# A change to a kernel

A Trainium2 kernel in raw Bass. Each change is traced through the code before it is run; then its result is given, and at the end why.

## The inputs

From the reference program:

~~~python
kernel_name = 'mk_adaln_d1_jaxref_r4_70e246'
_drawn_inputs = setup_inputs
def setup_inputs(seed: int=0):
    np.random.seed(seed)
    _w = jnp.asarray
    def _L0_attn_setup():
        import jax, jax.numpy as jnp
        import numpy as np
        N_HEADS = 16
        D_MODEL = 256
        SEQ_LEN = 512
        BATCH = 4
        key = jax.random.key(seed)
        k1, k2, k3 = jax.random.split(key, 3)
        std = 1.0 / np.sqrt(D_MODEL)
        x = jax.random.normal(k1, (BATCH, SEQ_LEN, D_MODEL), dtype=jnp.float32)
        w_qkv = std * jax.random.normal(k2, (D_MODEL, 3 * D_MODEL), dtype=jnp.float32)
        w_o = std * jax.random.normal(k3, (D_MODEL, D_MODEL), dtype=jnp.float32)
        return {'x': x, 'w_qkv': w_qkv, 'w_o': w_o}
    _L0_attn_in = _L0_attn_setup()
    def _L0_ffn_setup():
        import jax, jax.numpy as jnp
        import numpy as np
        N_EXPERTS = 8
        TOP_K = 2
        D_MODEL = 256
        HIDDEN = 1024
        ROUTED_H = 256
        BATCH, SEQ = (2, 1024)
        key = jax.random.key(seed)
        ks = jax.random.split(key, 8)
        std = 0.02
        return {'x': jax.random.normal(ks[0], (BATCH, SEQ, D_MODEL), dtype=jnp.float32), 'w12': std * jax.random.normal(ks[1], (N_EXPERTS, 2 * ROUTED_H, D_MODEL), dtype=jnp.float32), 'w3': std * jax.random.normal(ks[2], (N_EXPERTS, D_MODEL, ROUTED_H), dtype=jnp.float32), 'shared_w1': std * jax.random.normal(ks[3], (HIDDEN, D_MODEL), dtype=jnp.float32), 'shared_w2': std * jax.random.normal(ks[4], (HIDDEN, D_MODEL), dtype=jnp.float32), 'shared_w3': std * jax.random.normal(ks[5], (D_MODEL, HIDDEN), dtype=jnp.float32), 'router_w': std * jax.random.normal(ks[6], (N_EXPERTS, D_MODEL), dtype=jnp.float32), 'expert_bias': jnp.zeros((N_EXPERTS,), dtype=jnp.float32)}
    _L0_ffn_in = _L0_ffn_setup()
    _L0_c = _w((lambda *s: np.random.randn(*s).astype(np.float32) * 0.05)(8, 256))
    _L0_wmod = _w((lambda *s: np.random.randn(*s).astype(np.float32) * 0.05)(256, 6 * 256) * 256 ** (-0.5))
    _d = {'L0_attn_x': _L0_attn_in['x'], 'L0_attn_w_qkv': _L0_attn_in['w_qkv'], 'L0_attn_w_o': _L0_attn_in['w_o'], 'L0_ffn_w12': _L0_ffn_in['w12'], 'L0_ffn_w3': _L0_ffn_in['w3'], 'L0_ffn_shared_w1': _L0_ffn_in['shared_w1'], 'L0_ffn_shared_w2': _L0_ffn_in['shared_w2'], 'L0_ffn_shared_w3': _L0_ffn_in['shared_w3'], 'L0_ffn_router_w': _L0_ffn_in['router_w'], 'L0_ffn_expert_bias': _L0_ffn_in['expert_bias'], 'L0_c': _L0_c, 'L0_wmod': _L0_wmod}
    _x0 = _d['L0_attn_x']
    _d['L0_attn_x'] = jax.random.normal(jax.random.fold_in(jax.random.key(seed), 1), (8, 1024, 256), dtype=_x0.dtype)
    del _x0
    return _d
def setup_inputs(seed=0):
    import zlib
    import numpy as np
    out = dict(_drawn_inputs(seed))
    spreads = {'L0_ffn_expert_bias': (0.0, 0.8)}
    factors = {'L0_ffn_w12': 8.0,
     'L0_ffn_w3': 8.0,
     'L0_ffn_shared_w1': 6.794,
     'L0_ffn_shared_w2': 6.728,
     'L0_ffn_shared_w3': 6.709,
     'L0_ffn_router_w': 8.0}
    for name, (base, spread) in spreads.items():
        noise = np.random.default_rng([zlib.crc32(name.encode()), seed]).standard_normal(out[name].shape)
        drawn = base * np.exp(spread * noise) if base else spread * noise
        out[name] = jnp.asarray(drawn.astype(out[name].dtype))
    for name, factor in factors.items():
        out[name] = (out[name] * factor).astype(out[name].dtype)
    return out
~~~

## The kernel

This version passes the check below. Parts that the changes do not touch are left out, as marked.

~~~python
from contextlib import ExitStack
import concourse.bass as bass
from concourse import mybir
ALU = mybir.AluOpType
ACT = mybir.ActivationFunctionType
AX = mybir.AxisListType
F32 = mybir.dt.float32
U32 = mybir.dt.uint32
I32 = mybir.dt.int32
BF16 = mybir.dt.bfloat16
F16 = mybir.dt.float16
P = 128
B, T, D = 8, 1024, 256
NH, HD = 16, 16
NT, NF = T // P, D // P
GH = 4
NG = NH // GH
VW = HD + 1
NE, RH, SH = 8, 256, 1024
# ... lines 20 to 29 left out
ROW_HALF = 64
PAIRS = GH // 2
# ... lines 32 to 56 left out
TOPK = 2
ROWS = 256
RT = ROWS // P
ROUND = (B - 1, 1)
LIST = tuple(n * T + ROWS for n in ROUND)
LISTS = (0, NE * LIST[0] + ROWS)
LIST_ROWS = LISTS[1] + NE * LIST[1] + ROWS
TILES = tuple((n * T * TOPK + NE * (ROWS - 1)) // ROWS for n in ROUND)
ALL_TILES = sum(TILES)
# ... lines 66 to 71 stand in the diff
UPS = 2 * NS * 2
DOWNS = NT
# ... lines 74 to 96 left out
for t, kind, *at in TAIL:
    if kind == "up":
        TAIL_AT.setdefault(t + 1, []).append(("hid", at[0]))
    elif kind == "place":
        for n in range(4):
# ... lines 102 to 109 stand in the diff
END_AT = [
    [("fetch", 4), ("fetch", 5), ("fetch", 6), ("fetch", 7)],
# ... lines 112 to 122 left out
END_STEPS = 56
# ... lines 124 to 134 left out
def tile_step(i):
    return [("xr", i + 2)] * (i + 2 < ALL_TILES) + [("tup", i + 1)] * (i + 1 < ALL_TILES) + [("ty", i)] + [("tlo", i + 1)] * (i + 1 < ALL_TILES)
# ... lines 137 to 156 left out
        for table in tables:
# ... lines 158 to 204 left out
BUFFERS = 3
BUSY = {"scores": 5, "values": 7, "max": 8, "up": 4, "down": 10, "op": 30, "ot": 17, "ln": 16, "router": 25, "turn": 17, "qk": 34, "v": 37,
        "turn_out": 4, "max_turn": 8, "rank": 4, "count": 1, "xr": 11, "tup": 32, "ty": 15}
READ = {"scores": 13, "max": 15, "up": 26, "down": 7, "op": 15, "ot": 12, "ln": 15, "router": 22, "turn": 14, "qk": 26, "v": 16,
        "max_turn": 14, "rank": 6, "count": 4, "xr": 18, "tup": 18, "ty": 9}
# ... lines 210 to 216 left out
    now, free, owner, took, after = 0, [0] * BUFFERS, list(was), {}, {}
    closed = set(was)
    for kind, *at in WORK[v]:
        for of, reader in READER.items():
# ... lines 221 to 224 left out
        if kind in RINGED and use not in took:
# ... lines 226 to 233 left out
        if kind in RINGED and kind not in READER and (kind not in PARTS_OF or at[1] == PARTS_OF[kind] - 1):
# ... lines 235 to 245 left out
DVE_LOOP = 102
DVE_LAST = 113
# ... lines 248 to 259 stand in the diff
        def psum(name, shape, dt):
            return ctx.enter_context(nc.psum_tensor(name, shape, dt))
        def sem(name):
            return ctx.enter_context(nc.semaphore(name))
        arena = sb("arena", [P, 2 * NG * PAIRS * T + RING * 2 * GH * QC], F16)
# ... lines 265 to 298 left out
        desc = sb("desc", [P, NE], F32)
# ... lines 300 to 313 left out
        table = sb("table", [P, 2, ALL_TILES], I32)
        table_e = sb("table_e", [P, ALL_TILES], F32)
# ... lines 316 to 322 stand in the diff
        qk_stack = arena[:, 0:2 * NG * PAIRS * T].rearrange("p (g m i n) -> p g m i n", g=NG, m=2, i=PAIRS)
        q_stack, k_stack = qk_stack[:, :, 0, :, :], qk_stack[:, :, 1, :, :]
        flat = arena[:, 2 * NG * PAIRS * T:].bitcast(F32)
# ... lines 326 to 328 left out
        row_ids = rows16[:, :, ID_AT:RW].bitcast(I32)
        rows32 = rows16[:, :, :].rearrange("p t n -> p (t n)").bitcast(F32).rearrange("p (t n) -> p t n", t=NT)
        pad_rows = rows32[:, 0:RT, :]
# ... lines 332 to 348 left out
        tile_scores = [x[:, :, SCORE_AT:ID_AT].bitcast(F32) for x in tile_in]
        tile_ids = [x[:, :, ID_AT:RW].bitcast(U32) for x in tile_in]
        table_tmp = [in_feat1, in_feat1[:, RT * RW:]]
        in_parts = parts[:, :, :, :].rearrange("p s a n -> p (s a n)")
        tile_feat = [in_parts[:, c * 4 * ROWS:(c + 1) * 4 * ROWS].rearrange("p (a f n) -> p a f n", a=2, f=NF) for c in range(2)]
        tile_hot = [in_parts[0:2 * B, (8 + c) * ROWS:(9 + c) * ROWS] for c in range(4)]
        late = flat[:, RING // 2 * GH * QC:]
        tile_silu = [late[:, c * 2 * ROWS:(c + 1) * 2 * ROWS] for c in range(2)]
        tile_out = [late[:, (2 + c) * 2 * ROWS:(3 + c) * 2 * ROWS].rearrange("p (t d) -> p t d", d=D) for c in range(2)]
        tile_hidden = [late[:, (4 + c) * 2 * ROWS:(5 + c) * 2 * ROWS].bitcast(F16).rearrange("p (a h n) -> p a h n", a=2, h=2) for c in range(2)]
        tile_scale = [late[:, (6 + c) * 2 * ROWS:(7 + c) * 2 * ROWS] for c in range(2)]
        small = in_feat1[:, RT * RW + 512:]
        tile_sel = [small[:, c * RT * NE:(c + 1) * RT * NE].rearrange("p (t e) -> p t e", e=NE) for c in range(2)]
        tile_gate = [small[:, 64 + c * RT:64 + (c + 1) * RT] for c in range(4)]
        tile_id = [small[:, 128 + c * RT:128 + (c + 1) * RT].bitcast(U32) for c in range(4)]
        bank = [psum(f"bank{i}", [P, 1024], F32) for i in range(BUFFERS)]
        pv = psum("pv", [P, 512], F32)
        misc = psum("misc", [P, 512], F32)
        attended = [pv, misc]
        bank_b = [x[:, :].bitcast(F16) for x in bank]
        weights_in, pool_set, gates_stored = sem("weights_in"), sem("pool_set"), sem("gates_stored")
# ... lines 370 to 376 left out
        gates_in, gb_row_in, part_done = sem("gates_in"), sem("gb_row_in"), sem("part_done")
# ... lines 378 to 391 left out
        router_full, score_ready, chosen_ready = sem("router_full"), sem("score_ready"), sem("chosen_ready")
        rank_full, slots_ready, carried, count_full = sem("rank_full"), sem("slots_ready"), sem("carried"), sem("count_full")
        listed_done = sem("listed_done")
        up_full, silu_ready, hidden_ready = sem("up_full"), sem("silu_ready"), sem("hidden_ready")
        hidden_high, hidden_low = sem("hidden_high"), sem("hidden_low")
        down_full, out_scaled, out_ready = sem("down_full"), sem("out_scaled"), sem("out_ready")
        gb_in = sem("gb_in")
        pads_made, pads_out, table_ready, experts_in = sem("pads_made"), sem("pads_out"), sem("table_ready"), sem("experts_in")
        rows_in = [sem(f"rows_in{c}") for c in range(2)]
        tile_turned, tile_taken = sem("tile_turned"), sem("tile_taken")
        gate_step, gate_ready, id_ready = sem("gate_step"), sem("gate_ready"), sem("id_ready")
# ... lines 403 to 409 stand in the diff
        def past(count):
            return not isinstance(count, int) or count > 0
# ... lines 412 to 422 left out
            return f * DOWNS + (k + 1)
        def at_half(f, h):
# ... lines 425 to 433 stand in the diff
        def buffer_b(v, use):
            return bank_b[USES[v][use]]
        TILE_BANK = {"xr": 0, "tup": 1, "ty": 2}
        @block.sync
        def _(sp):
            def load_x1(hb):
                sp.dma_start(rows[:, :, :], x_v[bass.ds(hb, 1)].rearrange("o p t d -> (o p) t d")).then_inc(x1_in, 16)
            def load_x(b, h):
                t = slice(4 * h, 4 * h + 4)
                sp.dma_start(x_sb[:, t, :], x_v[bass.ds(b, 1)].rearrange("o p t d -> (o p) t d")[:, t, :]).then_inc(x_in[h], 16)
# ... lines 444 to 449 left out
            def stack(hb, g):
                sp.wait_ge(part_low, at_group(hb, g))
                for i in range(len(Q_PART)):
                    for s in range(2):
                        to, of = slice(ROW_HALF * s + HD * i, ROW_HALF * s + HD * i + HD), HD * PAIRS * s
# ... lines 455 to 461 left out
            def list_rows(row, n=ROWS):
                return list_dram[bass.ds(row, n), :].rearrange("(t p) d -> p t d", p=P)
            def fetch(e):
                g = ((e + 1) * 2 * UW - 1) // (2 * PAIRS * T)
                sp.wait_ge(exp_done, at_unit(B - 1, min(g, NG - 1) * GROUP + GROUP - 1))
                sp.wait_ge(expert_stored[e % 2], 16 * (e // 2 + 1))
                if g >= NG:
# ... lines 469 to 480 stand in the diff
                for kind, *at in WORK[v]:
                    if kind == "qk":
# ... lines 483 to 499 left out
                    elif kind == "store":
                        h = at[0]
                        sp.wait_ge(out_ready, at_down(f, 4 * h + 3))
                        apart(sp)
                        t = slice(4 * (h % 2), 4 * (h % 2) + 4)
                        sp.dma_start(acc_v[bass.ds(f + h // 2, 1)].rearrange("o p t d -> (o p) t d")[:, t, :], norm[:, t, :]).then_inc(part_done, 16)
# ... lines 506 to 520 stand in the diff
                            sp.dma_start(list_rows(row), pad_rows).then_inc(pads_out, 16)
                    elif kind == "first_tiles":
                        sp.wait_ge(pads_out, PADS_OUT)
                        sp.wait_ge(listed_done, at_half(B - 2, 1) * LISTED)
# ... lines 525 to 558 left out
            sp.dma_start(gb16[B:2 * B, :], gb_low).then_inc(gb_in, 16)
# ... lines 560 to 565 left out
            with sp.Fori(2, B - 1) as b:
                batch(b, "loop")
            batch(B - 1, "last")
            batch(B, "end")
# ... lines 570 to 585 stand in the diff
        def _(pool):
            gp = nc.gpsimd
            gp.memset(ident[:, :], 0.0).then_inc(pool_set, 1)
            gp.memset(mask[:, :], 0.0).then_inc(pool_set, 1)
            gp.memset(v_sb[:, :, :], 1.0).then_inc(pool_set, 1)
            for e in range(NE):
                gp.memset(desc[:, e:e + 1], float(NE - e)).then_inc(pool_set, 1)
            gp.memset(tri[:, :], 1.0).then_inc(pool_set, 1)
            gp.memset(ones[:, :], 1.0).then_inc(pool_set, 1)
            gp.memset(carry[:, :], 0.0).then_inc(pool_set, 1)
            for r in range(2):
                for e in range(NE):
# ... lines 598 to 604 stand in the diff
            pool.wait_ge(pool_set, 12 + 3 * NE)
            for b in range(B):
                gp.memset(hot_all[:, b, :].rearrange("p (r k) -> p r k", r=2)[:, :, b], 1.0).then_inc(pool_set, 1)
            gp.affine_select(tri[:, :], tri[:, :], [[1, P]], ALU.is_ge, 0.0, -1, -1).then_inc(pool_set, 1)
            gp.affine_select(ident[:, :], ident[:, :], [[-1, P]], ALU.not_equal, 1.0, 0, 1).then_inc(pool_set, 1)
            gp.affine_select(mask[:, :], mask[:, :], [[-1, P]], ALU.is_ge, NEG, 0, 1).then_inc(pool_set, 1)
            pool.wait_ge(pool_set, 15 + 3 * NE + B)
            gp.tensor_copy(ident_b[:, :], ident[:, :]).then_inc(pool_set, 1)
            gp.tensor_copy(ident_m[:, :], ident[:, :]).then_inc(pool_set, 1)
# ... lines 614 to 624 left out
            def row_rest(f, h):
# ... lines 626 to 629 left out
                gp.tensor_copy(rows16[:, t, HOT_AT:SCORE_AT], hot_all[:, bass.ds(f, 1), :].to_broadcast([P, 4, 2 * B])).then_inc(row_known, 1)
                gp.tensor_copy(row_ids[:, t, :], ids[:, bass.ds(f, 1), t].rearrange("p o t -> p t o")).then_inc(row_known, 1)
            def scatter(f, m):
                h = m // 4
                if m % 4 == 0:
                    pool.wait_ge(slots_ready, at_half(f, h))
                    apart(pool)
                    pool.wait_ge(row_known, f * 6 + (3 * h + 3))
                    apart(pool)
                    pool.wait_ge(row_low, at_half(f, h))
                    apart(pool)
# ... lines 641 to 659 stand in the diff
            def add_rest(f, k):
                pool.wait_ge(out_scaled, at_down(f, k))
                gp.tensor_tensor(norm[:, k % NT, :], norm[:, k % NT, :], x_sb[:, k % NT, :], ALU.add).then_inc(out_ready, 1)
            def move_v(b):
# ... lines 664 to 668 left out
                gp.tensor_copy(to, v_last[:, :, :].rearrange("p t (h d) -> p t h d", d=HD)).then_inc(v_moved, 1)
            def batch(b, v):
                f = b - 1
                units, tail, spill, head = BODY[v]
                for kind, *at in WORK[v]:
# ... lines 674 to 678 left out
                    elif kind == "halves":
                        row_halves(f, at[0])
# ... lines 681 to 687 stand in the diff
                        scatter(f, at[0])
                    elif kind == "hid":
# ... lines 690 to 703 left out
        def _(act):
            sc = nc.scalar
# ... lines 706 to 742 left out
            def exps(b, v, t):
# ... lines 744 to 748 left out
                of = buffer_of(v, ("scores", t))[:, :].rearrange("p (j n) -> p j n", j=GH)
# ... lines 750 to 757 left out
            def silu(f, v, k):
                act.wait_ge(hidden_low, at_up(f, k))
                act.wait_ge(up_full, at_up(f, k))
                of = buffer_of(v, ("up", k))[:, 0:512]
# ... lines 762 to 765 left out
            def hide(f, v, k):
# ... lines 767 to 774 left out
                sc.activation(hidden[:, 0, k % 8, :], silu_h[:, k % 2, :], ACT.Copy).then_inc(hidden_high, 1)
            def row_halves(f, v, h):
                if h == 0 or v in ("last", "end"):
                    act.wait_ge(head_turned, at_half(min(f + 1, B - 1), 1) if isinstance(f, int) else at_half(f + 1, 1))
                else:
                    act.wait_ge(head_turned, at_half(f + 2, 1))
# ... lines 781 to 814 stand in the diff
                units, tail, spill, head = BODY[v]
                for kind, *at in WORK[v]:
# ... lines 817 to 846 left out
                        tile_silu_of(at[0], buffer_of(v, ("tup", at[0])))
# ... lines 848 to 866 left out
            with act.Fori(2, B - 1) as b:
# ... lines 868 to 881 stand in the diff
            count = [0]
            def chain(ins, base):
                count[0] += 1
                ins.then_inc(dve_step, 1)
                dve.wait_ge(dve_step, base + count[0])
            def spread(base, x_of, t0, t1, done):
# ... lines 888 to 890 left out
                dve.wait_ge(dve_step, base + count[0])
# ... lines 892 to 1036 left out
            def make_table(r, v, base):
                n, first = TILES[r], r * TILES[0]
                length, tiles, end = (table_tmp[r][:, 8 * i:8 * i + 8] for i in range(3))
                index, which, start = (table_tmp[r][:, 24 + n * i:24 + n * (i + 1)] for i in range(3))
# ... lines 1041 to 1045 left out
                chain(vec.tensor_copy(length, buffer_of(v, ("count", r))[:, 0:NE]), base)
# ... lines 1047 to 1058 left out
                chain(vec.tensor_reduce(start, past, AX.X, ALU.add), base)
                chain(vec.tensor_tensor(index, index, start, ALU.subtract), base)
                chain(vec.tensor_scalar(index, index, float(ROWS), float(LISTS[r]), ALU.mult, ALU.add), base)
                chain(vec.scalar_tensor_tensor(index, which, float(LIST[r]), index, ALU.mult, ALU.add), base)
# ... lines 1063 to 1104 stand in the diff
                count[0] = 0
                base = {"first": DVE_SETUP, "second": DVE_SETUP + DVE_FIRST,
# ... lines 1107 to 1135 left out
                        mix_tile(at[0], buffer_of(v, ("tup", at[0])))
                    elif kind == "ty":
                        out_tile(at[0], buffer_of(v, ("ty", at[0])))
# ... lines 1139 to 1215 left out
            assert count[0] == DVE_SETUP, count[0]
            batch(0, "first")
            batch(1, "second")
            with dve.Fori(2, B - 1) as b:
# ... lines 1220 to 1237 stand in the diff
            s1 = [bank[2][:, 0:512], bank[2][:, 512:1024]]
            pe.wait_ge(c_ready, 1)
            pe.wait_ge(pool_set, POOL_SET)
# ... lines 1241 to 1379 left out
            def up(to, s, c, h, x, done):
                m, i = x // len(W_PART), x % len(W_PART)
                for f in range(NF):
                    last = mm(to[:, 512 * m:512 * m + 512], w_up[s][W_PART[i]][:, f, m * RH + h * P:m * RH + (h + 1) * P],
                              feat_parts[:, A_PART[i], f, c * 512:(c + 1) * 512],
# ... lines 1385 to 1406 stand in the diff
                    for m in range(2):
# ... lines 1408 to 1429 stand in the diff
            def down(f, to, k, i):
                t = k % 4
                for j in range(2 * NS):
                    last = mm(to[:, 0:D], hidden[:, A_PART[i], j, t * P:(t + 1) * P], w_down[j // 2][W_PART[i]][:, j % 2, :],
# ... lines 1434 to 1436 left out
            def batch(b, v):
                f = b - 1
                units, tail, spill, head = BODY[v]
                for kind, *at in WORK[v]:
# ... lines 1441 to 1512 left out
                    elif kind == "xr":
                        take(b, v, ("xr", at[0]))
                        tile_turn(at[0], buffer_b(v, ("xr", at[0])))
                    elif kind == "tup":
                        if at[0] == 0:
# ... lines 1518 to 1523 stand in the diff
                    elif kind == "turn":
                        turn1(b, v, at[0])
# ... lines 1526 to 1542 left out
            batch(1, "second")
            with pe.Fori(2, B - 1) as b:
# ... lines 1545 to 1565 stand in the diff
    from concourse.bass_utils import run_bass_kernel_spmd
    a = {n[3:]: np.asarray(v) for n, v in inputs.items()}
# ... lines 1568 to 1593 left out
~~~

## The check

Each version is built for the chip and then run in the instruction-level simulator with its race detector on. The run must end, and the outputs must be finite and agree with the reference within bounds. A version can fail by a data race, a semaphore race, a deadlock, NaN or inf, wrong values, a read of memory that it has not written, or a refusal by the build. The simulator fills memory that was never written with NaN and refuses most reads of bytes that still belong to an earlier tile. The race detector takes semaphore waits and drains, with what follows from them, as order. Queue order serves between TensorE's matmuls and transposes, except in the row-tile case below; on another engine it does not order a compute instruction's write after an earlier compute instruction's read, whatever the distance. It also counts as data races, when nothing orders them, two engines on one PSUM bank and 32-partition quadrant, reads included; two matmuls from different row tiles of one tiling mode into one bank and quadrant; and two Pool instructions in which different Q7 cores both read or both write the same 16 partitions, the cores being counted from each operand's start partition. A wait on an engine's compute instruction covers its earlier compute instructions. Most reads of SBUF or PSUM bytes last written under another tensor's name are refused, padding included.

## Change 1, to the kernel above

~~~diff
--- before.py
+++ after.py
@@ -66,6 +66,11 @@
 HOT_AT, SCORE_AT, ID_AT = 2 * D, 2 * D + 2 * B, 2 * D + 2 * B + 2 * NE
 RW = ID_AT + 2
 GB_SCALE = 4.0
+ALONE = 7
+MIXED = TILES[1] - ALONE
+ORDER = [(0, i) for i in range(TILES[0] - MIXED)]
+ORDER += [x for i in range(MIXED) for x in ((0, TILES[0] - MIXED + i), (1, i))]
+ORDER += [(1, i) for i in range(MIXED, TILES[1])]
 W_SCALE = 64.0
 W_PART, A_PART = (0, 1, 0), (0, 0, 1)
 UW = NF * 2 * RH + 2 * D
@@ -102,8 +107,10 @@
             TAIL_AT.setdefault(t + 1 + n, []).append(("scatter", 4 * at[0] + n))
 UNITS_OF_W = NS + NE
 FIRST_AT = {4 + 4 * n: [("share", n)] for n in range(UNITS_OF_W)}
-LAST_AT = {22: [("fetch", 0)], 32: [("pads",)], 34: [("fill",)], 42: [("fetch", 1)], 61: [("fetch", 2), ("fetch", 3)],
-           64: [("count", 0)], 66: [("table", 0)], 67: [("close",)], 76: [("first_tiles",)]}
+LAST_AT = {22: [("fetch", 0)], 31: [("pads", 1)], 65: [("pads", 0)], 42: [("fetch", 1)], 61: [("fetch", 2), ("fetch", 3)],
+           64: [("count", 0)], 66: [("table", 0)], 68: [("close",)], 76: [("first_tiles",)]}
+for n in range(NE + 1):
+    LAST_AT.setdefault(39 + 2 * n if n < 6 else 45 + 2 * n, []).append(("fill", n))
 END_FFN = [[("up", 0)]] + [[("hid", k - 1), ("up", k)] for k in range(1, 8)] + [[("hid", 7)]] + [[("down", k)] for k in range(4)]
 END_FFN += [[("up", 8), ("store", 0)]] + [[("hid", k - 1), ("up", k)] for k in range(9, 16)] + [[("hid", 15)]] + [[("down", k)] for k in range(4, 8)]
 END_FFN += [[("store", 1)]]
@@ -248,12 +255,12 @@
 POOL_SET = 17 + 3 * NE + B
 def adaln_layer(nc, x, w_qk, w_v, w_o, ffn_w, router_w, bias, c_t, w_mod, out):
     gates_dram = nc.dram_tensor("gates", [B, 4 * D], F32).ap()
-    acc_dram = nc.dram_tensor("acc", [B * T + ROWS, D], F32).ap()
+    acc_dram = nc.dram_tensor("acc", [B * T + 2 * ROWS, D], F32).ap()
     list_dram = nc.dram_tensor("lists", [LIST_ROWS, RW // 2], F32).ap()
     ffn_parts = nc.dram_tensor("ffn_parts", [NE, P, 2 * UW], F16).ap()
     x_v = x.rearrange("b (t p) d -> b p t d", p=P)
     acc_v = acc_dram[0:B * T, :].rearrange("(b t p) d -> b p t d", b=B, p=P)
-    spare_v = acc_dram[B * T:, :].rearrange("(t p) d -> p t d", p=P)
+    spare_v = acc_dram[B * T:, :].rearrange("(r t p) d -> r p t d", r=2, p=P)
     with ExitStack() as ctx:
         def sb(name, shape, dt):
             return ctx.enter_context(nc.sbuf_tensor(name, shape, dt))
@@ -316,7 +323,7 @@
         tails = sb("tails", [P, NE], I32)
         tile_i = sb("tile_i", [P, TILES[0]], I32)
         ids = sb("ids", [P, B, NT], I32)
-        pad_ids = sb("pad_ids", [P, RT], I32)
+        pad_ids = sb("pad_ids", [P, 2, RT], I32)
         hot_all = sb("hot_all", [P, B, 2 * B], F16)
         gb16 = sb("gb16", [2 * B, D], F16)
         eps = sb("eps", [P, 1], F32)
@@ -403,7 +410,8 @@
         tile_full, silu_done, tile_mixed = sem("tile_full"), sem("silu_done"), sem("tile_mixed")
         tile_high, tile_low = sem("tile_high"), sem("tile_low")
         scale_full, scale_ready = sem("scale_full"), sem("scale_ready")
-        y_full, y_ready, added, out_done = sem("y_full"), sem("y_ready"), sem("added"), sem("out_done")
+        y_full, y_ready, out_done = sem("y_full"), sem("y_ready"), sem("out_done")
+        added = [sem(f"added{r}") for r in range(2)]
         block = ctx.enter_context(nc.Block())
         def apart(engine):
             engine.sem_inc(waits_apart, 1)
@@ -425,9 +433,15 @@
             return f * 2 + (h + 1)
         def at_tile(i):
             return i + 1
+        def column(i):
+            return ORDER[i][1] + ORDER[i][0] * TILES[0]
+        def sums_of(engine, i):
+            engine.wait_ge(added[ORDER[i][0]], (ORDER[i][1] + 1) * ADDED)
         ADDED = 16 * RT
         STACK = 16 * 4 * len(Q_PART)
         SHIFTED = 16 * 2
+        FILLED = 16 * (RT * NE + 3)
+        PADS_OUT = FILLED + 16 * (NE + 1)
         LISTED = 16 * TOPK * NT // 2
         def buffer_of(v, use):
             return bank[USES[v][use]]
@@ -469,12 +483,15 @@
                     sp.wait_ge(values_done, at_unit(B - 1, SLOTS - 1 - RING // 2))
                 sp.dma_start(experts[:, e, :], ffn_parts[e]).then_inc(experts_in, 16)
             def load_tile(i):
+                r, n = ORDER[i]
                 if i >= 2:
                     sp.wait_ge(tile_turned, at_tile(i - 2))
                     sp.wait_ge(id_ready, at_tile(i - 2))
-                row = sp.value_load(table[0:1, 0, i:i + 1], min_val=0, max_val=LIST_ROWS - ROWS)
+                if (r, n) == (1, 0):
+                    sp.wait_ge(listed_done, 2 * B * LISTED)
+                    sp.wait_ge(table_ready, 2)
+                row = sp.value_load(table[0:1, 0, column(i):column(i) + 1], min_val=0, max_val=LIST_ROWS - ROWS)
                 sp.dma_start(tile_rows[i % 2], list_rows(row)).then_inc(rows_in[i % 2], 16)
-            PADS_OUT = 16 * ((RT + 1) * NE + 3)
             def batch(b, v):
                 f = b - 1
                 units, tail, spill, head = BODY[v]
@@ -506,15 +523,19 @@
                     elif kind == "fetch":
                         fetch(at[0])
                     elif kind == "fill":
+                        e = at[0]
                         sp.wait_ge(pads_made, 2)
-                        for e in range(NE):
+                        if e < NE:
                             to = list_dram[LISTS[1] + e * LIST[1]:LISTS[1] + (e + 1) * LIST[1], :].rearrange("(r t p) d -> p t r d", t=RT, p=P)
                             for t in range(RT):
                                 sp.dma_start(to[:, t], pad_rows[:, t:t + 1, :].to_broadcast([P, LIST[1] // ROWS, RW // 2])).then_inc(pads_out, 16)
-                        for row in (LISTS[1] - ROWS, LIST_ROWS - ROWS):
-                            sp.dma_start(list_rows(row), pad_rows).then_inc(pads_out, 16)
-                        sp.dma_start(spare_v, pad_rows[:, :, 0:D]).then_inc(pads_out, 16)
+                        else:
+                            sp.dma_start(list_rows(LIST_ROWS - ROWS), pad_rows).then_inc(pads_out, 16)
+                            for r in range(2):
+                                sp.dma_start(spare_v[r], pad_rows[:, :, 0:D]).then_inc(pads_out, 16)
                     elif kind == "close":
+                        sp.wait_ge(pads_made, 3)
+                        sp.dma_start(list_rows(LISTS[1] - ROWS), pad_rows).then_inc(pads_out, 16)
                         sp.wait_ge(table_ready, 1)
                         for e in range(NE):
                             row = sp.value_load(tails[0:1, e:e + 1], min_val=e * LIST[0], max_val=(e + 1) * LIST[0] - ROWS)
@@ -570,16 +591,16 @@
             def copy_out(b0, b1):
                 sp.dma_start(out[b0:b1].rearrange("b (p t) d -> p b (t d)", p=P),
                              acc_dram[b0 * T:b1 * T, :].rearrange("(b p t) d -> p b (t d)", p=P, t=NT)).then_inc(out_done, 16)
+            last = ORDER.index((0, TILES[0] - 1))
             for i in range(END_STEPS + 4, ALL_TILES):
-                if i == TILES[0]:
-                    sp.wait_ge(listed_done, 2 * B * LISTED)
-                    sp.wait_ge(table_ready, 2)
                 load_tile(i)
-                if i == TILES[0] + 5:
-                    sp.wait_ge(added, ADDED * TILES[0])
-                    for b in range(B - 1):
-                        copy_out(b, b + 1)
-            sp.wait_ge(added, ADDED * ALL_TILES)
+                if i >= last + 3:
+                    if i == last + 3:
+                        sums_of(sp, last)
+                    copy_out(i - last - 3, i - last - 2)
+            for b in range(ALL_TILES - last - 3, B - 1):
+                copy_out(b, b + 1)
+            sums_of(sp, ALL_TILES - 1)
             copy_out(B - 1, B)
             sp.wait_ge(out_done, 16 * B)
         @block.gpsimd
@@ -598,7 +619,7 @@
                     gp.memset(list_at[:, r, e:e + 1], float(LISTS[r] + e * LIST[r])).then_inc(pool_set, 1)
             gp.iota(tile_i[:, :], [[1, TILES[0]]], 0, 0).then_inc(pool_set, 1)
             gp.iota(ids[:, :, :].rearrange("p b t -> p (b t)"), [[P, B * NT]], 0, 1).then_inc(pool_set, 1)
-            gp.iota(pad_ids[:, :], [[P, RT]], B * T, 1).then_inc(pool_set, 1)
+            gp.iota(pad_ids[:, :, :].rearrange("p r t -> p (r t)"), [[P, 2 * RT]], B * T, 1).then_inc(pool_set, 1)
             gp.memset(hot_all[:, :, :], 0.0).then_inc(pool_set, 1)
             gp.memset(eps[:, :], EPS).then_inc(pool_set, 1)
             gp.memset(max_part[:, :, :, :], NEG).then_inc(pool_set, 1)
@@ -641,19 +662,23 @@
                 for n in range(2 * m, 2 * m + 2):
                     gp.indirect_dma_start(list_dram, bass.IndirectOffsetOnAxis(ap=slot_now[:, n % TOPK, n // TOPK:n // TOPK + 1], axis=0),
                                           rows32[:, n // TOPK, :], None).then_inc(listed_done, 16)
-            def make_pads():
-                pool.wait_ge(listed_done, at_half(B - 2, 0) * LISTED)
-                gp.memset(pad_rows, 0.0).then_inc(pads_made, 1)
-                pool.wait_ge(pads_made, 1)
-                gp.tensor_copy(row_ids[:, 0:RT, :], pad_ids[:, :].unsqueeze(2)).then_inc(pads_made, 1)
+            def make_pads(r):
+                if r == 1:
+                    pool.wait_ge(listed_done, at_half(B - 2, 0) * LISTED)
+                    gp.memset(pad_rows, 0.0).then_inc(pads_made, 1)
+                    pool.wait_ge(pads_made, 1)
+                else:
+                    pool.wait_ge(pads_out, FILLED)
+                gp.tensor_copy(row_ids[:, 0:RT, :], pad_ids[:, r, :].unsqueeze(2)).then_inc(pads_made, 1)
             def add_tile(i):
-                pool.wait_ge(part_done, 16 * (2 * B if i < TILES[0] else 2 * B + 2))
+                r, n = ORDER[i]
+                pool.wait_ge(part_done, 16 * (2 * B + 2 * r))
                 pool.wait_ge(y_ready, at_tile(i))
-                if i:
-                    pool.wait_ge(added, ADDED * i)
+                if n:
+                    pool.wait_ge(added[r], ADDED * n)
                 for t in range(RT):
                     gp.indirect_dma_start(acc_dram, bass.IndirectOffsetOnAxis(ap=tile_id[i % 4][:, t:t + 1], axis=0),
-                                          tile_out[i % 2][:, t, :], None, compute_op=ALU.add).then_inc(added, 16)
+                                          tile_out[i % 2][:, t, :], None, compute_op=ALU.add).then_inc(added[r], 16)
             def low(f, k):
                 pool.wait_ge(hidden_high, at_up(f, k))
                 gp.tensor_tensor(hidden[:, 1, k % 8, :], silu_h[:, k % 2, :], hidden[:, 0, k % 8, :], ALU.subtract).then_inc(hidden_low, 1)
@@ -681,7 +706,7 @@
                     elif kind == "route":
                         row_rest(f, at[0])
                     elif kind == "pads":
-                        make_pads()
+                        make_pads(at[0])
                     elif kind == "ty":
                         add_tile(at[0])
                     elif kind == "scatter":
@@ -781,34 +806,30 @@
                 if v == "last" and h == 1 or v == "end":
                     act.wait_ge(listed_done, (at_half(f, h) - 2) * LISTED)
                 if v == "end" and h == 0:
-                    act.wait_ge(pads_out, 16 * ((RT + 1) * NE + 3))
+                    act.wait_ge(pads_out, PADS_OUT)
                 act.wait_ge(norm2_ready, at_half(f, h))
                 t = slice(4 * h, 4 * h + 4)
                 sc.activation(rows16[:, t, 0:D], norm[:, t, :], ACT.Copy).then_inc(row_high, 1)
-            def take_rows(i, of, c=None):
-                c = i % 4 if c is None else c
+            def take_rows(i, of):
                 act.wait_ge(tile_turned, at_tile(i))
-                sc.activation(tile_feat[c % 2].rearrange("p a f n -> p (a f n)"), of[:, 0:4 * ROWS], ACT.Copy)
-                sc.activation(tile_hot[c], of[0:2 * B, 4 * ROWS:5 * ROWS], ACT.Copy).then_inc(tile_taken, 1)
-            def tile_silu_of(i, of, c=None):
-                c = i % 4 if c is None else c
-                if not isinstance(i, int) or i >= 2:
-                    act.wait_ge(tile_low, i - 1)
+                sc.activation(tile_feat[i % 2].rearrange("p a f n -> p (a f n)"), of[:, 0:4 * ROWS], ACT.Copy)
+                sc.activation(tile_hot[i % 4], of[0:2 * B, 4 * ROWS:5 * ROWS], ACT.Copy).then_inc(tile_taken, 1)
+            def tile_silu_of(i, of):
+                if i >= 2:
+                    act.wait_ge(tile_low, at_tile(i - 2))
                 act.wait_ge(tile_full, at_tile(i))
-                sc.activation(tile_silu[c % 2].rearrange("p (h n) -> p h n", h=2), of[:, :].rearrange("p (h m n) -> p h m n", h=2, m=2)[:, :, 0, :],
+                sc.activation(tile_silu[i % 2].rearrange("p (h n) -> p h n", h=2), of[:, :].rearrange("p (h m n) -> p h m n", h=2, m=2)[:, :, 0, :],
                               ACT.Silu, scale=1.0 / W_SCALE).then_inc(silu_done, 1)
-            def tile_hide(i, c=None):
-                c = i % 4 if c is None else c
-                if not isinstance(i, int) or i >= 2:
-                    act.wait_ge(y_full, i - 1)
+            def tile_hide(i):
+                if i >= 2:
+                    act.wait_ge(y_full, at_tile(i - 2))
+                    act.wait_ge(y_ready, at_tile(i - 2))
                 act.wait_ge(tile_mixed, at_tile(i))
-                sc.activation(tile_hidden[c % 2][:, 0, :, :].rearrange("p h n -> p (h n)"), tile_silu[c % 2], ACT.Copy).then_inc(tile_high, 1)
-                if not isinstance(i, int) or i >= 2:
-                    act.wait_ge(y_ready, i - 1)
+                sc.activation(tile_hidden[i % 2][:, 0, :, :].rearrange("p h n -> p (h n)"), tile_silu[i % 2], ACT.Copy).then_inc(tile_high, 1)
                 act.wait_ge(gate_ready, at_tile(i))
                 act.wait_ge(scale_full, at_tile(i))
                 for t in range(RT):
-                    last = sc.activation(tile_scale[c % 2][:, t * D:(t + 1) * D], pv[:, t * D:(t + 1) * D], ACT.Copy, scale=tile_gate[c][:, t:t + 1])
+                    last = sc.activation(tile_scale[i % 2][:, t * D:(t + 1) * D], pv[:, t * D:(t + 1) * D], ACT.Copy, scale=tile_gate[i % 4][:, t:t + 1])
                 last.then_inc(scale_ready, 1)
             def batch(b, v):
                 f = b - 1
@@ -868,14 +889,14 @@
                 batch(b, "loop")
             batch(B - 1, "last")
             batch(B, "end")
-            with act.Fori(END_STEPS // 4, (ALL_TILES - 2) // 4) as quad:
-                for c in range(4):
-                    i = quad * 4 + c
-                    take_rows(i + 2, bank_b[TILE_BANK["xr"]], (c + 2) % 4)
-                    tile_silu_of(i + 1, bank[TILE_BANK["tup"]], (c + 1) % 4)
-                    tile_hide(i + 1, (c + 1) % 4)
-            tile_silu_of(ALL_TILES - 1, bank[TILE_BANK["tup"]])
-            tile_hide(ALL_TILES - 1)
+            for i in range(END_STEPS, ALL_TILES):
+                for kind, n in tile_step(i):
+                    if kind == "xr":
+                        take_rows(n, bank_b[TILE_BANK["xr"]])
+                    elif kind == "tup":
+                        tile_silu_of(n, bank[TILE_BANK["tup"]])
+                    elif kind == "tlo":
+                        tile_hide(n)
         @block.vector
         def _(dve):
             vec = nc.vector
@@ -1063,42 +1084,30 @@
                 chain(vec.tensor_scalar(table[:, 0, first:first + n], index, float(LISTS[r] + NE * LIST[r]), None, ALU.min), base)
                 chain(vec.tensor_scalar(table_e[:, first:first + n], which, -1.0, float(NE), ALU.mult, ALU.add), base)
                 vec.tensor_scalar(table[:, 1, first:first + n], which, float(NE - 1), None, ALU.min).then_inc(table_ready, 1)
-            def know_tile(i, c=None):
-                c = i % 4 if c is None else c
-                if not isinstance(i, int):
-                    dve.wait_ge(rows_in[c % 2], (i - c % 2) * 8 + 16)
-                    apart(dve)
-                    e = table_e[:, bass.ds(i, 1)]
-                else:
-                    dve.wait_ge(rows_in[c % 2], (i // 2 + 1) * 16)
-                    e = table_e[:, i:i + 1]
-                vec.scalar_tensor_tensor(tile_sel[c % 2], desc[:, :].unsqueeze(1).to_broadcast([P, RT, NE]), e, tile_scores[c % 2],
-                                         ALU.is_equal, ALU.mult).then_inc(gate_step, 1)
+            def know_tile(i):
+                dve.wait_ge(rows_in[i % 2], (i // 2 + 1) * 16)
+                vec.scalar_tensor_tensor(tile_sel[i % 2], desc[:, :].unsqueeze(1).to_broadcast([P, RT, NE]), table_e[:, column(i):column(i) + 1],
+                                         tile_scores[i % 2], ALU.is_equal, ALU.mult).then_inc(gate_step, 1)
                 dve.wait_ge(gate_step, at_tile(i))
-                if not isinstance(i, int):
-                    apart(dve)
-                vec.tensor_reduce(tile_gate[c], tile_sel[c % 2], AX.X, ALU.add).then_inc(gate_ready, 1)
-                if not isinstance(i, int) or i >= 4:
-                    dve.wait_ge(added, (i - 3) * ADDED)
-                vec.tensor_copy(tile_id[c].unsqueeze(2), tile_ids[c % 2]).then_inc(id_ready, 1)
-            def mix_tile(i, of, c=None):
-                c = i % 4 if c is None else c
+                vec.tensor_reduce(tile_gate[i % 4], tile_sel[i % 2], AX.X, ALU.add).then_inc(gate_ready, 1)
+                if i >= 4:
+                    sums_of(dve, i - 4)
+                vec.tensor_copy(tile_id[i % 4].unsqueeze(2), tile_ids[i % 2]).then_inc(id_ready, 1)
+            def mix_tile(i, of):
                 dve.wait_ge(silu_done, at_tile(i))
                 h2 = of[:, :].rearrange("p (h m n) -> p h m n", h=2, m=2)[:, :, 1, :]
-                s = tile_silu[c % 2].rearrange("p (h n) -> p h n", h=2)
+                s = tile_silu[i % 2].rearrange("p (h n) -> p h n", h=2)
                 vec.scalar_tensor_tensor(s, h2, 1.0 / W_SCALE, s, ALU.mult, ALU.mult).then_inc(tile_mixed, 1)
-            def tile_rest(i, c=None):
-                c = i % 4 if c is None else c
+            def tile_rest(i):
                 dve.wait_ge(tile_high, at_tile(i))
-                hid = tile_hidden[c % 2].rearrange("p a h n -> p a (h n)")
-                vec.tensor_tensor(hid[:, 1, :], tile_silu[c % 2], hid[:, 0, :], ALU.subtract).then_inc(tile_low, 1)
-            def out_tile(i, of, c=None):
-                c = i % 4 if c is None else c
-                if not isinstance(i, int) or i >= 2:
-                    dve.wait_ge(added, (i - 1) * ADDED)
+                hid = tile_hidden[i % 2].rearrange("p a h n -> p a (h n)")
+                vec.tensor_tensor(hid[:, 1, :], tile_silu[i % 2], hid[:, 0, :], ALU.subtract).then_inc(tile_low, 1)
+            def out_tile(i, of):
+                if i >= 2:
+                    sums_of(dve, i - 2)
                 dve.wait_ge(scale_ready, at_tile(i))
                 dve.wait_ge(y_full, at_tile(i))
-                vec.tensor_tensor(tile_out[c % 2].rearrange("p t d -> p (t d)"), of[:, 0:RT * D], tile_scale[c % 2], ALU.mult).then_inc(y_ready, 1)
+                vec.tensor_tensor(tile_out[i % 2].rearrange("p t d -> p (t d)"), of[:, 0:RT * D], tile_scale[i % 2], ALU.mult).then_inc(y_ready, 1)
             def batch(b, v):
                 f = b - 1
                 units, tail, spill, head = BODY[v]
@@ -1220,18 +1229,16 @@
                 batch(b, "loop")
             batch(B - 1, "last")
             batch(B, "end")
-            with dve.Fori(END_STEPS // 4, (ALL_TILES - 2) // 4) as quad:
-                for c in range(4):
-                    i = quad * 4 + c
-                    know_tile(i + 2, (c + 2) % 4)
-                    mix_tile(i + 1, bank[TILE_BANK["tup"]], (c + 1) % 4)
-                    out_tile(i, bank[TILE_BANK["ty"]], c)
-                    tile_rest(i + 1, (c + 1) % 4)
-            i = ALL_TILES - 1
-            mix_tile(i, bank[TILE_BANK["tup"]])
-            out_tile(i - 1, bank[TILE_BANK["ty"]])
-            tile_rest(i)
-            out_tile(i, bank[TILE_BANK["ty"]])
+            for i in range(END_STEPS, ALL_TILES):
+                for kind, n in tile_step(i):
+                    if kind == "xr":
+                        know_tile(n)
+                    elif kind == "tup":
+                        mix_tile(n, bank[TILE_BANK["tup"]])
+                    elif kind == "ty":
+                        out_tile(n, bank[TILE_BANK["ty"]])
+                    elif kind == "tlo":
+                        tile_rest(n)
         @block.tensor
         def _(pe):
             mm = nc.tensor.matmul
@@ -1385,22 +1392,18 @@
                               start=(i == 0 and f == 0), stop=(i == len(W_PART) - 1 and f == NF - 1))
                 if x == PARTS_OF["up"] - 1:
                     last.then_inc(done, 1)
-            def tile_turn(i, to, c=None):
-                c = (i % 4 if c is None else c) % 2
-                pe.wait_ge(rows_in[c], (i // 2 + 1) * 16 if isinstance(i, int) else (i - c) * 8 + 16)
+            def tile_turn(i, to):
+                c = i % 2
+                pe.wait_ge(rows_in[c], (i // 2 + 1) * 16)
                 for t in range(RT):
                     for k in range(2 * NF):
                         nc.tensor.transpose(to[:, k * ROWS + t * P:k * ROWS + (t + 1) * P], tile_in[c][:, t, k * P:(k + 1) * P], ident_b[:, :])
                     last = nc.tensor.transpose(to[0:2 * B, 4 * ROWS + t * P:4 * ROWS + (t + 1) * P], tile_in[c][:, t, HOT_AT:SCORE_AT], ident_b[:, :])
                 last.then_inc(tile_turned, 1)
             def expert_of(i):
-                if not isinstance(i, int):
-                    apart(pe)
-                e = pe.value_load(table[0:1, 1, bass.ds(i, 1)], min_val=0, max_val=NE - 1)
+                e = pe.value_load(table[0:1, 1, column(i):column(i) + 1], min_val=0, max_val=NE - 1)
                 return lambda at, n: experts[:, bass.ds(e, 1), at:at + n].rearrange("p o n -> p (o n)")
-            def tile_up(i, to, c=None):
-                c4 = i % 4 if c is None else c
-                c = c4 % 2
+            def tile_up(i, to):
                 weights = expert_of(i)
                 pe.wait_ge(tile_taken, at_tile(i))
                 for h in range(2):
@@ -1408,22 +1411,21 @@
                         for x in range(len(W_PART)):
                             for f in range(NF):
                                 last = mm(to[:, 512 * h + ROWS * m:512 * h + ROWS * (m + 1)],
-                                          weights(W_PART[x] * UW + f * 2 * RH + m * RH + h * P, P), tile_feat[c][:, A_PART[x], f, :],
+                                          weights(W_PART[x] * UW + f * 2 * RH + m * RH + h * P, P), tile_feat[i % 2][:, A_PART[x], f, :],
                                           start=(x == 0 and f == 0), stop=(x == len(W_PART) - 1 and f == NF - 1))
                 last.then_inc(tile_full, 1)
-                if not isinstance(i, int) or i >= 1:
-                    pe.wait_ge(scale_ready, i)
+                if i >= 1:
+                    pe.wait_ge(scale_ready, at_tile(i - 1))
                 for t in range(RT):
-                    last = mm(pv[:, t * D:(t + 1) * D], tile_hot[c4][:, t * P:(t + 1) * P], gb16[:, :], start=True, stop=True)
+                    last = mm(pv[:, t * D:(t + 1) * D], tile_hot[i % 4][:, t * P:(t + 1) * P], gb16[:, :], start=True, stop=True)
                 last.then_inc(scale_full, 1)
-            def tile_down(i, to, c=None):
-                c = i % 4 if c is None else c
+            def tile_down(i, to):
                 weights = expert_of(i)
                 pe.wait_ge(tile_low, at_tile(i))
                 for t in range(RT):
                     for x in range(len(W_PART)):
                         for h in range(2):
-                            last = mm(to[:, t * D:(t + 1) * D], tile_hidden[c % 2][:, A_PART[x], h, t * P:(t + 1) * P],
+                            last = mm(to[:, t * D:(t + 1) * D], tile_hidden[i % 2][:, A_PART[x], h, t * P:(t + 1) * P],
                                       weights(W_PART[x] * UW + NF * 2 * RH + h * D, D),
                                       start=(x == 0 and h == 0), stop=(x == len(W_PART) - 1 and h == 1))
                 last.then_inc(y_full, 1)
@@ -1518,6 +1520,8 @@
                             pe.wait_ge(gb_in, 16)
                             pe.wait_ge(experts_in, 16 * NE)
                             pe.wait_ge(table_ready, 1)
+                        if ORDER[at[0]] == (1, 0):
+                            pe.wait_ge(table_ready, 2)
                         tile_up(at[0], take(b, v, ("tup", at[0])))
                     elif kind == "ty":
                         tile_down(at[0], take(b, v, ("ty", at[0])))
@@ -1545,21 +1549,19 @@
                 batch(b, "loop")
             batch(B - 1, "last")
             batch(B, "end")
-            with pe.Fori(END_STEPS // 4, (ALL_TILES - 2) // 4) as quad:
-                for c in range(4):
-                    i = quad * 4 + c
-                    pe.wait_ge(tile_taken, i + 2)
-                    tile_turn(i + 2, bank_b[TILE_BANK["xr"]], (c + 2) % 4)
-                    pe.wait_ge(tile_mixed, i + 1)
-                    tile_up(i + 1, bank[TILE_BANK["tup"]], (c + 1) % 4)
-                    pe.wait_ge(y_ready, i)
-                    tile_down(i, bank[TILE_BANK["ty"]], c)
-            for i in range(ALL_TILES - 2, ALL_TILES):
-                if i + 1 < ALL_TILES:
-                    pe.wait_ge(tile_mixed, i + 1)
-                    tile_up(i + 1, bank[TILE_BANK["tup"]])
-                pe.wait_ge(y_ready, i)
-                tile_down(i, bank[TILE_BANK["ty"]])
+            for i in range(END_STEPS, ALL_TILES):
+                for kind, n in tile_step(i):
+                    if kind == "xr":
+                        pe.wait_ge(tile_taken, at_tile(n - 1))
+                        tile_turn(n, bank_b[TILE_BANK["xr"]])
+                    elif kind == "tup":
+                        if ORDER[n] == (1, 0):
+                            pe.wait_ge(table_ready, 2)
+                        pe.wait_ge(tile_mixed, at_tile(n - 1))
+                        tile_up(n, bank[TILE_BANK["tup"]])
+                    elif kind == "ty":
+                        pe.wait_ge(y_ready, at_tile(n - 1))
+                        tile_down(n, bank[TILE_BANK["ty"]])
 def kernel(**inputs):
     import numpy as np
     import concourse.bacc as bacc
~~~

### Trace

**1. Hunks.**
- Constants: `ORDER` interleaves the rounds.
- Schedule: `pads` is split into (1) at 31 and (0) at 65; `close` goes from 67 to 68; `fill` is split into nine items.
- DRAM: `acc` gains 256 rows, `spare_v` gains an r axis; in SBUF `pad_ids` gains one too.
- Semaphores: `added` becomes two; `column`, `sums_of` and `FILLED` are new, and `PADS_OUT` moves out of SP's section.
- SP: `load_tile` uses `ORDER`; `fill`, `close` and the final copies change.
- Pool: `pad_ids` iota, `make_pads(r)`, `add_tile`.
- ACT, DVE, PE: the `Fori` tails are unrolled through `tile_step`; `tile_hide` moves its `y_ready` wait.

**2. ORDER.** TILES = (14336+2040)//256 = 63 and (2048+2040)//256 = 15; ALL_TILES = 78. MIXED = 8. Indices 0..54 are (0,0..54), then (0,55) at 55, (1,0) at 56, up to (0,62) at 69 and (1,7) at 70, then (1,8..14) at 71..77. The total is 55+16+7 = 78. `column(56)` = 63 and `column(77)` = 77, inside the table of 78.

**3. Pad counts.** Fills 0..7 issue 2 DMAs each, 16 in all; fill 8 issues 1+2 = 3. FILLED = 16*(2*8+3) = 304 = 16*19, exact. `close` issues 1+8 = 9, so PADS_OUT = 304+144 = 448 = 16*28. Fill steps are 39, 41, 43, 45, 47, 49, then 57, 59, 61. All precede `pads 0` at 65.

**4. Can `make_pads(0)` overwrite ids still being read?** It waits `pads_out, FILLED`. Until `pads_made` reaches 3, only the 19 fill DMAs can have incremented, because `close` starts with `sp.wait_ge(pads_made, 3)`. All 304 therefore means that all 19 have landed. The copy makes pads_made 3 (memset 1, copy 2, copy 3). The zeros in the rest of `pad_rows` persist.

**5. Does Pool at step 65 block what SP needs to reach fill 8?** SP at step 61 first runs fetch 2 and 3. With UW = 1536, g = 9215//4096 = 2 and 12287//4096 = 2, so they wait for the third group's exps, and for stored experts from the first batches. Neither names a Pool item of step 65 or later. `pads 1` at 31 waits for 13*LISTED, which needs half 0's scatters queued earlier on Pool. The lines fixing the positions of those scatters are left out, so this move by one step cannot be confirmed or refuted.

**6. End-batch overwrite of the pad rows.** ACT's `row_halves` waits `pads_out, PADS_OUT` at v = end, h = 0, now 448, and so covers `close`. The waits at the head of Pool's `row_rest` are left out.

**7. Pad ids.** The iota gives B*T + p + 128*(2r+t): r=0 covers 8192..8447 and r=1 covers 8448..8703. `acc` has 8704 rows. Round 0's clamp is LISTS[0]+8*LIST[0] = LISTS[1]-ROWS, and `close` writes that list with r=0 ids. Round 1's clamp is LIST_ROWS-ROWS, written in fill 8 with r=1 ids. The tails of lists 0 are written after pads_made 3, also with r=0 ids. Both spare blocks are zeroed.

**8. Can adds of both rounds be in flight on one row?** Tile (0,56) waits only on `added[0]` at 56*32, tile (1,1) only on `added[1]` at 32. Accumulating DMAs lose updates on shared bytes, as the Trainium skill's DMA page warns. Round 0 touches tokens of batches 0..6 plus 8192..8447; round 1 touches batch 7 plus 8448..8703. The rows are disjoint, which is what the second spare block provides. Within a round each tile waits for all earlier ones. Inside one tile, 256 consecutive pads have 256 distinct ids.

**9. Which increments can meet the waits on `added`?** In round r, add n+1 is issued only after `added[r]` = 32*(n+1). A wait for (n+1)*ADDED hence needs both DMAs of tile n, and later increments come only after it. i=58 in `out_tile`: sums_of(56) is `added[1]` >= 32; i=59: sums_of(57), (0,56), is `added[0]` >= 57*32. These are the last readers of `tile_out[i % 2]`. `know_tile` at i=60 waits sums_of(56), the reader of `tile_id[0]`.

**10. First round-1 tile.** `load_tile(56)` waits for listed_done 16*LISTED, all batches, and table_ready 2 before `value_load`; later SP loads follow. PE waits table_ready 2 before `tile_up(56)`, in the batch path. DVE wrote `table_e` through `chain`, which waits. Is table 1 built in the end batch before DVE's `know_tile(56)` (step 54) and PE's `tup 56` (step 55)? `("table", 1)` must lie in the end batch: its bank comes from `buffer_of(v, ("count", r))`, so it shares a batch with `("count", 1)`, and batch 7, which is round 1, is routed only there. Its place among the tile steps is left out. Once final rows are routed, its data depend on scores and counts, not on tiles.

**11. Batch 7's stores.** Pool's add of index 56 waits part_done 16*18. Its place is after the end batch, whose tile steps end at 55. SP's remaining work before store 1 needs no add of 56.

**12. PE tail.** i=56: xr 58 waits tile_taken 58, tup 57 waits tile_mixed 57, ty 56 waits y_ready 56; the removed loop waited i+2, i+1 and i, the same numbers. i=76: no xr, tup 77 waits mixed 77, ty 76 waits y_ready 76. i=77: ty 77 waits y_ready 77, produced by `out_tile(76)`. The banks are thus free before reuse.

**13. ACT tail.** `take_rows(58)` overwrites `tile_feat[0]`, read by tile_up(56). PE issues tup 56 before xr 58, so `tile_turned` 59 covers it. `tile_silu_of(57)` waits tile_low 56, after both readers of tile 55. `tile_hide(57)` waits y_full 56 and y_ready 56 ahead of the hidden write. Could the earlier wait form a cycle? y_ready 56 is `out_tile(55)`, earlier on DVE than rest(57), needing y_full 56, scale_ready 56 and the add of 53. None needs hide(57).

**14. DVE tail.** Step i runs know(i+2), mix(i+1), out(i), rest(i+1), the removed order. Step 76 gives mix 77, out 76, rest 77; step 77 gives out 77. The removed `apart` calls separated waits in register-indexed loops, which no longer exist here.

**15. SP tail.** Loads run 60..77. At i=72, sums_of(69) waits `added[0]` = 63*32; add 69 needs loads up to 71, already issued. Copies 0..5 go at 72..77, copy 6 follows, then `added[1]` = 15*32 and copy 7. That is eight increments, matching `16 * B`. Copies 0..6 read rows that round 1 never adds to.

**16. Names and legality.** `PADS_OUT` now sits in the outer scope, visible to ACT. The iota and the `pad_ids[:, r, :].unsqueeze(2)` copy stay in SBUF on Pool, with the same partitions on both sides. One more semaphore is small.

**17. Weighing.** No fault follows from the printed lines. The riskiest new access is the concurrent accumulate of both rounds into `acc_dram`, closed by the disjoint rows of `pad_ids[:, r, :]`. What remains is the unseen place of scatters before step 31 and of table 1 before tile 56; a misplacement would be a deadlock. The forecast is a pass.

Verdict before the run: it passes the check (chance of passing: 80 in 100).

### Result

The version passed the check. It also gave the right result on a Trainium2 chip.

## Why change 1 passed

A near version failed with a data race:

~~~text
RaceCondition: Single-core race (core 0)
READ(acc) without proper synchronization with prior op WRITE(acc) that updates added0 to 1888, but this READ only waited on added0 >= 1856. Both are SDMA packets (numbered per (queue, engine) ring, over the whole run, in the order their producers registered them): prior is packet #251 on SWDGE queue 0 (qPoolDynamic) engine 8; current is packet #253 on SWDGE queue 0 (qPoolDynamic) engine 8: same ring (engine 8), but no packet from #251 up to (not including) #253 carries DMB, and a bit on the later packet itself orders nothing before it. Remedy: DMB on the earlier packet (or one between them) if [cut]
[cut]
~~~

From that version to this one (the hunks that bear on the fault; 2 others are left out):

~~~diff
--- before.py
+++ after.py
@@ -108,6 +108,6 @@
 UNITS_OF_W = NS + NE
 FIRST_AT = {4 + 4 * n: [("share", n)] for n in range(UNITS_OF_W)}
-LAST_AT = {22: [("fetch", 0)], 31: [("pads",)], 42: [("fetch", 1)], 61: [("fetch", 2), ("fetch", 3)],
-           64: [("count", 0)], 66: [("table", 0)], 67: [("close",)], 76: [("first_tiles",)]}
+LAST_AT = {22: [("fetch", 0)], 31: [("pads", 1)], 65: [("pads", 0)], 42: [("fetch", 1)], 61: [("fetch", 2), ("fetch", 3)],
+           64: [("count", 0)], 66: [("table", 0)], 68: [("close",)], 76: [("first_tiles",)]}
 for n in range(NE + 1):
     LAST_AT.setdefault(39 + 2 * n if n < 6 else 45 + 2 * n, []).append(("fill", n))
@@ -256,10 +256,10 @@
 def adaln_layer(nc, x, w_qk, w_v, w_o, ffn_w, router_w, bias, c_t, w_mod, out):
     gates_dram = nc.dram_tensor("gates", [B, 4 * D], F32).ap()
-    acc_dram = nc.dram_tensor("acc", [B * T + ROWS, D], F32).ap()
+    acc_dram = nc.dram_tensor("acc", [B * T + 2 * ROWS, D], F32).ap()
     list_dram = nc.dram_tensor("lists", [LIST_ROWS, RW // 2], F32).ap()
     ffn_parts = nc.dram_tensor("ffn_parts", [NE, P, 2 * UW], F16).ap()
     x_v = x.rearrange("b (t p) d -> b p t d", p=P)
     acc_v = acc_dram[0:B * T, :].rearrange("(b t p) d -> b p t d", b=B, p=P)
-    spare_v = acc_dram[B * T:, :].rearrange("(t p) d -> p t d", p=P)
+    spare_v = acc_dram[B * T:, :].rearrange("(r t p) d -> r p t d", r=2, p=P)
     with ExitStack() as ctx:
         def sb(name, shape, dt):
@@ -324,5 +324,5 @@
         tile_i = sb("tile_i", [P, TILES[0]], I32)
         ids = sb("ids", [P, B, NT], I32)
-        pad_ids = sb("pad_ids", [P, RT], I32)
+        pad_ids = sb("pad_ids", [P, 2, RT], I32)
         hot_all = sb("hot_all", [P, B, 2 * B], F16)
         gb16 = sb("gb16", [2 * B, D], F16)
@@ -441,4 +441,6 @@
         STACK = 16 * 4 * len(Q_PART)
         SHIFTED = 16 * 2
+        FILLED = 16 * (RT * NE + 3)
+        PADS_OUT = FILLED + 16 * (NE + 1)
         LISTED = 16 * TOPK * NT // 2
         def buffer_of(v, use):
@@ -530,8 +531,10 @@
                                 sp.dma_start(to[:, t], pad_rows[:, t:t + 1, :].to_broadcast([P, LIST[1] // ROWS, RW // 2])).then_inc(pads_out, 16)
                         else:
-                            for row in (LISTS[1] - ROWS, LIST_ROWS - ROWS):
-                                sp.dma_start(list_rows(row), pad_rows).then_inc(pads_out, 16)
-                            sp.dma_start(spare_v, pad_rows[:, :, 0:D]).then_inc(pads_out, 16)
+                            sp.dma_start(list_rows(LIST_ROWS - ROWS), pad_rows).then_inc(pads_out, 16)
+                            for r in range(2):
+                                sp.dma_start(spare_v[r], pad_rows[:, :, 0:D]).then_inc(pads_out, 16)
                     elif kind == "close":
+                        sp.wait_ge(pads_made, 3)
+                        sp.dma_start(list_rows(LISTS[1] - ROWS), pad_rows).then_inc(pads_out, 16)
                         sp.wait_ge(table_ready, 1)
                         for e in range(NE):
@@ -617,5 +620,5 @@
             gp.iota(tile_i[:, :], [[1, TILES[0]]], 0, 0).then_inc(pool_set, 1)
             gp.iota(ids[:, :, :].rearrange("p b t -> p (b t)"), [[P, B * NT]], 0, 1).then_inc(pool_set, 1)
-            gp.iota(pad_ids[:, :], [[P, RT]], B * T, 1).then_inc(pool_set, 1)
+            gp.iota(pad_ids[:, :, :].rearrange("p r t -> p (r t)"), [[P, 2 * RT]], B * T, 1).then_inc(pool_set, 1)
             gp.memset(hot_all[:, :, :], 0.0).then_inc(pool_set, 1)
             gp.memset(eps[:, :], EPS).then_inc(pool_set, 1)
@@ -660,9 +663,12 @@
                     gp.indirect_dma_start(list_dram, bass.IndirectOffsetOnAxis(ap=slot_now[:, n % TOPK, n // TOPK:n // TOPK + 1], axis=0),
                                           rows32[:, n // TOPK, :], None).then_inc(listed_done, 16)
-            def make_pads():
-                pool.wait_ge(listed_done, at_half(B - 2, 0) * LISTED)
-                gp.memset(pad_rows, 0.0).then_inc(pads_made, 1)
-                pool.wait_ge(pads_made, 1)
-                gp.tensor_copy(row_ids[:, 0:RT, :], pad_ids[:, :].unsqueeze(2)).then_inc(pads_made, 1)
+            def make_pads(r):
+                if r == 1:
+                    pool.wait_ge(listed_done, at_half(B - 2, 0) * LISTED)
+                    gp.memset(pad_rows, 0.0).then_inc(pads_made, 1)
+                    pool.wait_ge(pads_made, 1)
+                else:
+                    pool.wait_ge(pads_out, FILLED)
+                gp.tensor_copy(row_ids[:, 0:RT, :], pad_ids[:, r, :].unsqueeze(2)).then_inc(pads_made, 1)
             def add_tile(i):
                 r, n = ORDER[i]
@@ -701,5 +707,5 @@
                         row_rest(f, at[0])
                     elif kind == "pads":
-                        make_pads()
+                        make_pads(at[0])
                     elif kind == "ty":
                         add_tile(at[0])
~~~

The risk is that neighbouring adds of the two rounds into `acc_dram` are no longer ordered against each other. `added` is now one semaphore per round, and of the two `add_tile` waits only on its own round's. Real tokens cannot collide, since round 0 owns batches 0 to 6 and round 1 owns batch 7. Pad rows could.

In the near version every pad carried an id from the one block 8192..8447. The message gives a write that takes `added0` to 1888 = 59*32, the end of tile (0,58). The later read had only 1856 = 58*32 behind it. `ORDER` puts (0,58) at 61 and (1,3) at 62. So the pair is likely the second DMA of (0,58) and the read side of the accumulate of (1,3), both reaching a spare row. The message adds that sharing a ring does not order them. The DMA skill page agrees: an accumulate reads its destination and writes it later, with nothing holding the bytes between.

Here `[[P, 2 * RT]], B * T, 1` gives round 1 the ids 8448..8703, `acc` has 8704 rows, and `make_pads(r)` copies `pad_ids[:, r, :]`. Re-using the pad buffer is safe: `pool.wait_ge(pads_out, FILLED)` needs all 19 fill DMAs, and `close` starts with `sp.wait_ge(pads_made, 3)`.

The trace in hindsight. The forecast was right. Step 8 decided it, naming the disjoint spare blocks, with steps 4 and 7 closing how the ids get there. One statement in step 8 is false: "Tile (0,56) waits only on `added[0]` at 56*32, tile (1,1) only on `added[1]` at 32". Both also wait on `part_done` (256 and 288) and `y_ready` (58 and 59). Through `out_tile`, `y_ready` brings in the add two places earlier, so only neighbours in `ORDER` are unordered. Steps 5, 6, 10 and 11 leaned on left-out lines: the scatters before step 31, the head of `row_rest`, the place of the second table, and Pool's tail. The pass settles those doubts for this version.

To carry over. When one completion semaphore for accumulating DMAs is split so that two streams may overlap, check that their destination rows are disjoint, padding and dummy rows included.
